# A change to a kernel

A Trainium2 kernel in Tile for eight cores. Each change is traced through the code before it is run; then its result is given, and at the end why.

## The reference

~~~python
import numpy as np
import jax
import jax.numpy as jnp
def _softmax(x, axis=-1):
    return jax.nn.softmax(x, axis=axis)
def _gelu(x):
    return jax.nn.gelu(x, approximate=True)
def _silu(x):
    return jax.nn.silu(x)
def _sigmoid(x):
    return jax.nn.sigmoid(x)
def _layernorm(x, axis=-1, eps=1e-05):
    m = jnp.mean(x, axis=axis, keepdims=True)
    v = jnp.var(x, axis=axis, keepdims=True)
    return (x - m) / jnp.sqrt(v + eps)
def _scatter_add(tgt, idx, src, axis=0):
    return tgt.at[idx].add(src)
def _segment_sum(src, seg, n):
    return jax.ops.segment_sum(src, seg, n)
kernel_name = 'mk_adj_ffn_d1_adj_r2_e09bed'
def setup_float32(seed: int=0):
    np.random.seed(seed)
    _w = jnp.asarray
    def _rec_inputs():
        import jax
        import jax.numpy as jnp
        _gk = jax.random.key(0)
        x = -0.0002928 + 1 * jax.random.normal(jax.random.fold_in(_gk, 1), (128, 128, 256), jnp.float32)
        _a = jax.random.bernoulli(jax.random.fold_in(_gk, 2), 0.0625, (128, 128))
        _a = jnp.logical_or(_a, jnp.swapaxes(_a, -1, -2))
        _a = jnp.logical_or(_a, jnp.eye(128, dtype=bool))
        _af = _a.astype(jnp.float32)
        adj = _af
        return (x, adj)
    x, adj = _rec_inputs()
    def _L0_gnn_setup():
        import jax, jax.numpy as jnp
        import numpy as np
        B, N, D, H = (4, 1024, 256, 8)
        HD = D // H
        key = jax.random.key(0)
        ks = jax.random.split(key, 10)
        x = jax.random.normal(ks[0], (B, N, D), dtype=jnp.float32)
        adj = (jax.random.uniform(ks[1], (N, N)) < 0.1).astype(jnp.float32)
        s = 1.0 / np.sqrt(D)
        Wq = jax.random.normal(ks[2], (D, D), dtype=jnp.float32) * s
        Wk = jax.random.normal(ks[3], (D, D), dtype=jnp.float32) * s
        Wv = jax.random.normal(ks[4], (D, D), dtype=jnp.float32) * s
        Wo = jax.random.normal(ks[5], (D, D), dtype=jnp.float32) * s
        bq = jnp.zeros((D,), jnp.float32)
        bk = jnp.zeros((D,), jnp.float32)
        bv = jnp.zeros((D,), jnp.float32)
        bo = jnp.zeros((D,), jnp.float32)
        return {'x': x, 'adj': adj, 'Wq': Wq, 'bq': bq, 'Wk': Wk, 'bk': bk, 'Wv': Wv, 'bv': bv, 'Wo': Wo, 'bo': bo}
    _L0_gnn_all = _L0_gnn_setup()
    _L0_gnn_in = {k: v for k, v in _L0_gnn_all.items() if k in ('Wq', 'bq', 'Wk', 'bk', 'Wv', 'bv', 'Wo', 'bo')}
    del _L0_gnn_all
    def _L0_ffn_setup():
        import jax, jax.numpy as jnp
        import numpy as np
        NUM_EXPERTS = 8
        TOP_K = 2
        key = jax.random.key(0)
        ks = jax.random.split(key, 5)
        B, N, E, H, X = (8, 1024, 256, 384, NUM_EXPERTS)
        s_in = 0.02
        return {'x': jax.random.normal(ks[0], (B, N, E), dtype=jnp.float32), 'Wg': jax.random.normal(ks[1], (E, X), dtype=jnp.float32) * s_in, 'bg': jnp.zeros((X,), dtype=jnp.float32), 'W1': jax.random.normal(ks[2], (X, E, H), dtype=jnp.float32) * (1.0 / np.sqrt(E)), 'b1': jnp.zeros((X, H), dtype=jnp.float32), 'W2': jax.random.normal(ks[3], (X, H, E), dtype=jnp.float32) * (1.0 / np.sqrt(H)), 'b2': jnp.zeros((X, E), dtype=jnp.float32)}
    _L0_ffn_all = _L0_ffn_setup()
    _L0_ffn_in = {k: v for k, v in _L0_ffn_all.items() if k in ('Wg', 'bg', 'W1', 'b1', 'W2', 'b2')}
    del _L0_ffn_all
    return {'x': x, 'adj': adj, 'L0_gnn_Wq': _L0_gnn_in['Wq'], 'L0_gnn_bq': _L0_gnn_in['bq'], 'L0_gnn_Wk': _L0_gnn_in['Wk'], 'L0_gnn_bk': _L0_gnn_in['bk'], 'L0_gnn_Wv': _L0_gnn_in['Wv'], 'L0_gnn_bv': _L0_gnn_in['bv'], 'L0_gnn_Wo': _L0_gnn_in['Wo'], 'L0_gnn_bo': _L0_gnn_in['bo'], 'L0_ffn_Wg': _L0_ffn_in['Wg'], 'L0_ffn_bg': _L0_ffn_in['bg'], 'L0_ffn_W1': _L0_ffn_in['W1'], 'L0_ffn_b1': _L0_ffn_in['b1'], 'L0_ffn_W2': _L0_ffn_in['W2'], 'L0_ffn_b2': _L0_ffn_in['b2']}
def reference_float32(x, adj, L0_gnn_Wq, L0_gnn_bq, L0_gnn_Wk, L0_gnn_bk, L0_gnn_Wv, L0_gnn_bv, L0_gnn_Wo, L0_gnn_bo, L0_ffn_Wg, L0_ffn_bg, L0_ffn_W1, L0_ffn_b1, L0_ffn_W2, L0_ffn_b2):
    import jax
    import jax.numpy as jnp
    def _L0_gnn_ref(x, adj, Wq, bq, Wk, bk, Wv, bv, Wo, bo):
        import jax, jax.numpy as jnp
        import numpy as np
        B, N, D, H = (4, 1024, 256, 8)
        HD = D // H
        b, n, d = x.shape
        q = (x @ Wq + bq).reshape(b, n, H, HD)
        k = (x @ Wk + bk).reshape(b, n, H, HD)
        v = (x @ Wv + bv).reshape(b, n, H, HD)
        scores = jnp.einsum('bqhd,bkhd->bhqk', q, k) / jnp.sqrt(jnp.float32(HD))
        scores = scores + (1.0 - adj)[None, None, :, :] * -1000000000.0
        attn = jax.nn.softmax(scores, axis=-1)
        out = jnp.einsum('bhqk,bkhd->bqhd', attn, v).reshape(b, n, d)
        return out @ Wo + bo
    def _L0_ffn_ref(x, Wg, bg, W1, b1, W2, b2):
        import jax, jax.numpy as jnp
        import numpy as np
        NUM_EXPERTS = 8
        TOP_K = 2
        scores = jnp.einsum('bne,ex->bnx', x, Wg) + bg
        topk_vals, topk_idx = jax.lax.top_k(scores, TOP_K)
        gates = jax.nn.softmax(topk_vals, axis=-1)
        h = jnp.einsum('bne,xeh->bnxh', x, W1) + b1
        h = jax.nn.gelu(h, approximate=False)
        expert_out = jnp.einsum('bnxh,xhe->bnxe', h, W2) + b2
        onehot = jax.nn.one_hot(topk_idx, NUM_EXPERTS, dtype=x.dtype)
        combine = jnp.einsum('bnk,bnkx->bnx', gates, onehot)
        out = jnp.einsum('bnx,bnxe->bne', combine, expert_out)
        return out
    x = x + _L0_gnn_ref(_layernorm(x, axis=-1), adj, L0_gnn_Wq, L0_gnn_bq, L0_gnn_Wk, L0_gnn_bk, L0_gnn_Wv, L0_gnn_bv, L0_gnn_Wo, L0_gnn_bo)
    x = x + _L0_ffn_ref(_layernorm(x, axis=-1), L0_ffn_Wg, L0_ffn_bg, L0_ffn_W1, L0_ffn_b1, L0_ffn_W2, L0_ffn_b2)
    return x
_drawn_inputs = setup_float32
def setup_float32(seed=0):
    import zlib
    import numpy as np
    out = dict(_drawn_inputs(seed))
    spreads = {'L0_gnn_bq': (0.0, 0.1),
     'L0_gnn_bk': (0.0, 0.1),
     'L0_gnn_bv': (0.0, 0.1),
     'L0_gnn_bo': (0.0, 0.1),
     'L0_ffn_bg': (0.0, 0.1),
     'L0_ffn_b1': (0.0, 0.1),
     'L0_ffn_b2': (0.0, 0.1)}
    factors = {}
    for name, (base, spread) in spreads.items():
        noise = np.random.default_rng([zlib.crc32(name.encode()), seed]).standard_normal(out[name].shape)
        drawn = base * np.exp(spread * noise) if base else spread * noise
        out[name] = jnp.asarray(drawn.astype(out[name].dtype))
    for name, factor in factors.items():
        out[name] = (out[name] * factor).astype(out[name].dtype)
    return out
def setup_inputs():
    return {k: jnp.asarray(v).astype(jnp.bfloat16) for k, v in setup_float32(0).items()}
def reference(**inputs):
    out = reference_float32(**{k: v.astype(jnp.float32) for k, v in inputs.items()})
    return jax.tree.map(lambda v: v.astype(jnp.bfloat16), out)
~~~

## The kernel

This version passes the check below. Lines that stand in the diff are not repeated here, as marked.

~~~python
# ... lines 1 to 14 stand in the diff
    import contextlib
    nc = tc.nc
# ... lines 17 to 72 stand in the diff
        bo_f = cst.tile([128, D], HF, name="bo_f")
        nc.gpsimd.memset(bo_f[:], 0.0)
# ... lines 75 to 93 stand in the diff
            for j in range(n):
                nc.vector.bn_stats(out=stt[:, j, :], in_=src(j))
                nc.vector.bn_aggr(out=mv[:, j, :], in_=stt[:, j, :])
            rs = wk.tile([128, n], F32, name="rs" + nm)
            ve = wk.tile([128, n], F32, name="ve" + nm)
# ... lines 99 to 226 stand in the diff
                cc.remote_dma_broadcast_einops(dst[:], ob[:], remote_sem=recv, repeat="R p j f -> S p R j f")
                cc.wait_inc(recv, 16, acquire=[dst[:]])
# ... lines 229 to 231 stand in the diff
~~~

## The check

Each version is built for the chip and then run in the instruction-level simulator with its race detector on. The run must end, and the outputs must be finite and agree with the reference within bounds. A version can fail by a data race, a semaphore race, a deadlock, NaN or inf, wrong values, a read of memory that it has not written, or a refusal by the build. The simulator fills memory that was never written with NaN and refuses most reads of bytes that still belong to an earlier tile. Tile gives a tile its slot at its first write; tiles of one tag take their slots in the order in which the code first writes them, while other ready work may be reordered; a deadlock over slots is found when the kernel is built. The race detector takes semaphore waits and drains, with what follows from them, as order. Queue order serves between TensorE's matmuls and transposes, except in the row-tile case below; on another engine it does not order a compute instruction's write after an earlier compute instruction's read, whatever the distance. It also counts as data races, when nothing orders them, two engines on one PSUM bank and 32-partition quadrant, reads included; two matmuls from different row tiles of one tiling mode into one bank and quadrant; and two Pool instructions in which different Q7 cores both read or both write the same 16 partitions, the cores being counted from each operand's start partition. A wait on an engine's compute instruction covers its earlier compute instructions. Most reads of SBUF or PSUM bytes last written under another tensor's name are refused, padding included.

## Change 1, to the kernel above

~~~diff
--- before.py
+++ after.py
@@ -1,14 +1,23 @@
 import numpy as np
+import concourse.bass as bass
 from concourse import mybir
 BF = mybir.dt.bfloat16
 HF = mybir.dt.float16
 F32 = mybir.dt.float32
+I32 = mybir.dt.int32
+U32 = mybir.dt.uint32
 ALU = mybir.AluOpType
 AF = mybir.ActivationFunctionType
 AX = mybir.AxisListType
 NB, D, NE, HID = 16, 256, 8, 384
 SCALE = float(1.0 / np.sqrt(32.0))
-DEN_SCALE = 2.0 ** -40
+DEN_SCALE = 2.0 ** -14
+NSEG = 2
+TPS = NB // NSEG
+CAP = TPS * 128
+BS = 256
+NBLK = (2 * CAP - NE) // BS + NE
+ROWS = NE * CAP + BS
 def input_shard_spec():
     return {"x": (("core_a", "core_b", "hbm"), None, None)}
 def kernel(tc, ins, outs):
@@ -17,56 +26,55 @@
     out = outs[0]
     g = lambda n: ins["L0_" + n]
     with contextlib.ExitStack() as st:
+        st.enter_context(nc.allow_low_precision(reason="integer-valued indices and counts"))
         cst = st.enter_context(tc.sbuf_pool(name="cst", bufs=1))
         wk = st.enter_context(tc.sbuf_pool(name="wk", bufs=2))
+        fk = st.enter_context(tc.sbuf_pool(name="fk", bufs=3))
         pt = st.enter_context(tc.psum_pool(name="pt", bufs=1))
-        pm = st.enter_context(tc.psum_pool(name="pm", bufs=3))
-        psc = st.enter_context(tc.psum_pool(name="psc", bufs=1))
+        pm = st.enter_context(tc.psum_pool(name="pm", bufs=7))
         x_sb = cst.tile([128, NB, D], BF, name="x_sb")
         wq = cst.tile([128, 2, D], BF, name="wq")
         wkk = cst.tile([128, 2, D], BF, name="wkk")
         wv = cst.tile([128, 2, D], BF, name="wv")
         wo = cst.tile([128, 2, D], BF, name="wo")
         wg = cst.tile([128, 2, NE], BF, name="wg")
-        w1 = cst.tile([128, NE, 2, HID], BF, name="w1")
-        w2 = cst.tile([128, NE, 3, D], BF, name="w2")
+        w1 = cst.tile([128, NE * 2 * HID], BF, name="w1")
+        w2 = cst.tile([128, NE * 3 * D], BF, name="w2")
         adj = cst.tile([128, 128], BF, name="adj")
-        brow = cst.tile([48, 128], BF, name="brow")
+        brow = cst.tile([8, 128], BF, name="brow")
+        b1r = cst.tile([NE, HID], BF, name="b1r")
+        b2r = cst.tile([NE, D], BF, name="b2r")
         bo_row = cst.tile([1, D], BF, name="bo_row")
         bg_row = cst.tile([128, NE], BF, name="bg_row")
         xr = ins["x"].rearrange("b t d -> t b d")
-        nc.sync.dma_start(out=x_sb[:, 0:4, :], in_=xr[:, 0:4, :])
+        nc.sync.dma_start(out=x_sb[:, 0:2, :], in_=xr[:, 0:2, :])
         nc.scalar.dma_start(out=wq[:], in_=g("gnn_Wq").rearrange("(c p) n -> p c n", p=128))
+        nc.sync.dma_start(out=x_sb[:, 2:4, :], in_=xr[:, 2:4, :])
         nc.scalar.dma_start(out=wkk[:], in_=g("gnn_Wk").rearrange("(c p) n -> p c n", p=128))
-        nc.scalar.dma_start(out=adj[:], in_=ins["adj"][:, :])
-        nc.sync.dma_start(out=wv[:], in_=g("gnn_Wv").rearrange("(c p) n -> p c n", p=128))
         nc.sync.dma_start(out=brow[0:2, :], in_=g("gnn_bq").rearrange("(c p) -> c p", p=128))
         nc.sync.dma_start(out=brow[2:4, :], in_=g("gnn_bk").rearrange("(c p) -> c p", p=128))
         nc.sync.dma_start(out=brow[4:6, :], in_=g("gnn_bv").rearrange("(c p) -> c p", p=128))
-        nc.sync.dma_start(out=brow[6:30, :], in_=g("ffn_b1").rearrange("e (c p) -> (e c) p", p=128))
-        nc.sync.dma_start(out=brow[30:46, :], in_=g("ffn_b2").rearrange("e (c p) -> (e c) p", p=128))
+        nc.scalar.dma_start(out=adj[:], in_=ins["adj"][:, :])
+        nc.scalar.dma_start(out=wv[:], in_=g("gnn_Wv").rearrange("(c p) n -> p c n", p=128))
         nc.scalar.dma_start(out=wo[:], in_=g("gnn_Wo").rearrange("(c p) n -> p c n", p=128))
         nc.sync.dma_start(out=bo_row[:], in_=g("gnn_bo").rearrange("(o n) -> o n", o=1))
         nc.sync.dma_start(out=wg[:], in_=g("ffn_Wg").rearrange("(c p) n -> p c n", p=128))
         nc.gpsimd.dma_start(out=bg_row[:], in_=g("ffn_bg").rearrange("(o n) -> o n", o=1).to_broadcast([128, NE]))
-        for k in range(1, 4):
+        nc.sync.dma_start(out=x_sb[:, 4:8, :], in_=xr[:, 4:8, :])
+        nc.sync.dma_start(out=b2r[:], in_=g("ffn_b2")[:, :])
+        nc.sync.dma_start(out=b1r[:], in_=g("ffn_b1")[:, :])
+        for k in range(2, 4):
             nc.sync.dma_start(out=x_sb[:, 4 * k:4 * k + 4, :], in_=xr[:, 4 * k:4 * k + 4, :])
-        for k in range(2):
-            nc.scalar.dma_start(out=w1[:, 4 * k:4 * k + 4], in_=g("ffn_W1")[4 * k:4 * k + 4].rearrange("e (c p) n -> p e c n", p=128))
-            nc.sync.dma_start(out=w2[:, 4 * k:4 * k + 4], in_=g("ffn_W2")[4 * k:4 * k + 4].rearrange("e (c p) n -> p e c n", p=128))
+        nc.sync.dma_start(out=w1[:].rearrange("p (e c n) -> p e c n", e=NE, c=2), in_=g("ffn_W1").rearrange("e (c p) n -> p e c n", p=128))
+        nc.sync.dma_start(out=w2[:].rearrange("p (e c n) -> p e c n", e=NE, c=3), in_=g("ffn_W2").rearrange("e (c p) n -> p e c n", p=128))
         idh = cst.tile([128, 128], HF, name="idh")
         idb = cst.tile([128, 128], BF, name="idb")
         nc.gpsimd.memset(idb[:], 1.0)
         nc.gpsimd.affine_select(out=idb[:], in_=idb[:], pattern=[[-1, 128]], compare_op=ALU.is_equal,
                                 fill=0.0, base=0, channel_multiplier=1)
         nc.vector.tensor_copy(idh[:], idb[:])
-        b2z = cst.tile([128, NE, D], BF, name="b2z")
-        nc.gpsimd.memset(b2z[:], 0.0)
-        nc.scalar.dma_start(out=b2z[0:1], in_=g("ffn_b2").rearrange("(o e) n -> o e n", o=1))
         mhalf = cst.tile([128, 4], F32, name="mhalf")
         nc.gpsimd.memset(mhalf[:], -0.5)
-        ones_c = cst.tile([128, 32], BF, name="ones_c")
-        nc.gpsimd.memset(ones_c[:], DEN_SCALE)
         row1 = cst.tile([128, 128], HF, name="row1")
         nc.gpsimd.memset(row1[:], 0.0)
         nc.gpsimd.memset(row1[0:1, :], 1.0)
@@ -75,19 +83,48 @@
         mb = cst.tile([128, 128], BF, name="mb")
         big = 1e9 / SCALE
         nc.vector.tensor_scalar(out=mb[:], in0=adj[:], scalar1=big, scalar2=-big, op0=ALU.mult, op1=ALU.add)
-        bT = cst.tile([128, 48], F32, name="bT")
+        ones_h = cst.tile([128, 128], HF, name="ones_h")
+        nc.gpsimd.memset(ones_h[:], 1.0)
+        tri = cst.tile([128, 128], HF, name="tri")
+        nc.gpsimd.affine_select(out=tri[:], in_=ones_h[:], pattern=[[1, 128]], compare_op=ALU.is_gt,
+                                fill=0.0, base=0, channel_multiplier=-1)
+        iota_e = cst.tile([128, NE], F32, name="iota_e")
+        iota_i = cst.tile([128, 64], I32, name="iota_i")
+        nc.gpsimd.iota(iota_i[:, 0:NE], pattern=[[1, NE]], base=0, channel_multiplier=0)
+        nc.vector.tensor_copy(iota_e[:], iota_i[:, 0:NE])
+        iota_b = cst.tile([128, NBLK], F32, name="iota_b")
+        nc.gpsimd.iota(iota_i[:, 8:8 + NBLK], pattern=[[1, NBLK]], base=0, channel_multiplier=0)
+        nc.vector.tensor_copy(iota_b[:], iota_i[:, 8:8 + NBLK])
+        iota_p = cst.tile([128, 1], F32, name="iota_p")
+        nc.gpsimd.iota(iota_i[:, 40:41], pattern=[[1, 1]], base=0, channel_multiplier=1)
+        nc.vector.tensor_copy(iota_p[:], iota_i[:, 40:41])
+        ebase = cst.tile([128, NE], F32, name="ebase")
+        nc.vector.tensor_scalar(out=ebase[:], in0=iota_e[:], scalar1=float(CAP), scalar2=None, op0=ALU.mult)
+        b256 = cst.tile([128, NBLK], F32, name="b256")
+        nc.vector.tensor_scalar(out=b256[:], in0=iota_b[:], scalar1=float(BS), scalar2=None, op0=ALU.mult)
+        i256 = cst.tile([128, CAP // BS], F32, name="i256")
+        nc.vector.tensor_scalar(out=i256[:], in0=iota_b[:, 0:CAP // BS], scalar1=float(BS), scalar2=None, op0=ALU.mult)
+        le8 = cst.tile([128, NE, NE], F32, name="le8")
+        nc.vector.tensor_tensor(out=le8[:], in0=iota_e[:].unsqueeze(1).to_broadcast([128, NE, NE]),
+                                in1=iota_e[:].unsqueeze(2).to_broadcast([128, NE, NE]), op=ALU.is_le)
+        bT = cst.tile([128, 8], F32, name="bT")
         tb = pt.tile([128, 512], BF, name="tb", tag="tp")
-        nc.tensor.transpose(tb[:, 0:46], brow[0:46, :], idb[0:46, 0:46])
-        nc.vector.tensor_copy(bT[:, 0:46], tb[:, 0:46])
+        nc.tensor.transpose(tb[:, 0:6], brow[0:6, :], idb[0:6, 0:6])
+        nc.vector.tensor_copy(bT[:, 0:6], tb[:, 0:6])
         bvT = cst.tile([128, 2], BF, name="bvT")
         nc.vector.tensor_copy(bvT[:], tb[:, 4:6])
         pb = pm.tile([128, 512], F32, name="pb", tag="mm")
         for c in range(2):
             nc.tensor.matmul(pb[0:1, 0:D], bvT[:, c:c + 1], wo[:, c, :], start=(c == 0), stop=(c == 1))
         nc.vector.tensor_tensor(out=bo_f[0:1, :], in0=pb[0:1, 0:D], in1=bo_row[:], op=ALU.add)
-        xn2T = cst.tile([128, 2, NB * 128], HF, name="xn2T")
         x1 = cst.tile([128, NB, D], F32, name="x1")
-        G = cst.tile([128, NB, NE], F32, name="G")
+        oh = cst.tile([128, NB, 2, NE], HF, name="oh")
+        pos = cst.tile([128, NB, 2], F32, name="pos")
+        posi = cst.tile([128, NB, 2], I32, name="posi")
+        gidx = cst.tile([128, NB, 2], I32, name="gidx")
+        gt = cst.tile([128, NB, 2], F32, name="gt")
+        xg = [nc.dram_tensor(f"xg{s}", (ROWS, D), HF) for s in range(NSEG)]
+        yg = [nc.dram_tensor(f"yg{s}", (NBLK * BS, D), HF) for s in range(NSEG)]
         def layernorm_stats(src, n, nm):
             stt = wk.tile([128, n, 6], F32, name="stt" + nm)
             mv = wk.tile([128, n, 2], F32, name="mv" + nm)
@@ -99,128 +136,240 @@
             nc.vector.tensor_scalar(out=ve[:], in0=mv[:, :, 1], scalar1=1e-5, scalar2=None, op0=ALU.add)
             nc.gpsimd.tensor_tensor(out=rs[:], in0=ve[:], in1=mhalf[:, 0:n], op=ALU.pow)
             return mv, rs
-        for q in range(4):
-            mv, rs = layernorm_stats(lambda j: x_sb[:, 4 * q + j, :], 4, "a")
-            xn = wk.tile([128, 4, D], HF, name="xn")
+        acc_prev = [None]
+        def unit(u):
+            t = 2 * u
+            seg = t // TPS
+            mv, rs = layernorm_stats(lambda j: x_sb[:, t + j, :], 2, "a")
+            xn = wk.tile([128, 2, D], HF, name="xn")
+            for j in range(2):
+                nc.vector.tensor_scalar(out=xn[:, j, :], in0=x_sb[:, t + j, :], scalar1=mv[:, j, 0:1],
+                                        scalar2=rs[:, j:j + 1], op0=ALU.subtract, op1=ALU.mult)
+            tp = pt.tile([128, 2, 2, 128], HF, name="tp", tag="tp")
+            for c in range(2):
+                for j in range(2):
+                    nc.tensor.transpose(tp[:, c, j, :], xn[:, j, 128 * c:128 * c + 128], idh[:])
+            xnT = wk.tile([128, 2, 256], HF, name="xnT")
+            nc.vector.tensor_copy(xnT[:], tp[:].rearrange("p c j n -> p c (j n)"))
+            qk = []
+            for w, b0 in ((wq, 0), (wkk, 2)):
+                dst = wk.tile([128, 2, 256], HF, name=f"qk{b0}")
+                ps = pm.tile([128, 2, 256], F32, name="ps", tag="mm")
+                for c in range(2):
+                    for k in range(2):
+                        nc.tensor.matmul(ps[:, c, :], w[:, k, 128 * c:128 * c + 128], xnT[:, k, :], start=(k == 0), stop=(k == 1))
+                for c in range(2):
+                    nc.scalar.activation(dst[:, c, :], ps[:, c, :], AF.Identity, bias=bT[:, b0 + c:b0 + c + 1])
+                qk.append(dst)
+            qT, kT = qk
+            v = wk.tile([128, 2, 8, 33], HF, name="v")
+            nc.gpsimd.memset(v[:, :, :, 32:33], DEN_SCALE)
+            ps = pm.tile([128, 2, D], F32, name="psv", tag="mm")
+            for j in range(2):
+                for k in range(2):
+                    nc.tensor.matmul(ps[:, j, :], xnT[:, k, 128 * j:128 * j + 128], wv[:, k, :],
+                                     start=(k == 0), stop=(k == 1))
+            nc.scalar.copy(v[:, :, :, 0:32], ps[:].rearrange("p j (h d) -> p j h d", h=8))
+            E_ = wk.tile([128, 4, 2, 2, 128], BF, name="E_")
+            scs = []
+            for r in range(4):
+                sc = pm.tile([128, 2, 2, 128], F32, name="sc", tag="mm")
+                scs.append(sc)
+                nc.tensor.matmul(sc[:], mb[:], idb[:].unsqueeze(1).to_broadcast([128, 4, 128]),
+                                 start=True, stop=False, skip_group_check=True)
+            for b in range(2):
+                for c in range(2):
+                    for r in range(4):
+                        nc.tensor.matmul(scs[r][:, b, c, :], kT[32 * r:32 * r + 32, c, 128 * b:128 * b + 128],
+                                         qT[32 * r:32 * r + 32, c, 128 * b:128 * b + 128], start=False,
+                                         stop=(b == 1 and c == 1), skip_group_check=True)
+            for r in range(4):
+                nc.scalar.activation(E_[:, r], scs[r][:], AF.Exp, scale=SCALE)
+            an = wk.tile([128, 2, 8, 32], HF, name="an")
+            for b in range(2):
+                nm = pm.tile([128, 8, 33], F32, name="nm", tag="mm")
+                for c in range(2):
+                    for r in range(4):
+                        h = 4 * c + r
+                        nc.tensor.matmul(nm[:, h, :], E_[:, r, b, c, :], v[:, b, h, :], start=True, stop=True)
+                rec = wk.tile([128, 8], F32, name="rec")
+                nc.vector.reciprocal(rec[:], nm[:, :, 32])
+                nc.vector.scalar_tensor_tensor(out=an[:, b], in0=nm[:, :, 0:32], scalar=DEN_SCALE,
+                                               in1=rec[:].unsqueeze(2).to_broadcast([128, 8, 32]), op0=ALU.mult, op1=ALU.mult)
+            tp = pt.tile([128, 2, 2, 128], HF, name="tpa", tag="tp")
+            for j in range(2):
+                for c in range(2):
+                    nc.tensor.transpose(tp[:, j, c, :], an[:, j, 4 * c:4 * c + 4, :].rearrange("p h d -> p (h d)"), idh[:])
+            aT = wk.tile([128, 2, 2, 128], HF, name="aT")
+            nc.vector.tensor_copy(aT[:], tp[:])
+            xp = pm.tile([128, 2, D], F32, name="xp", tag="mm")
+            for j in range(2):
+                nc.tensor.matmul(xp[:, j, :], idb[:], x_sb[:, t + j, :], start=True, stop=False)
+                nc.tensor.matmul(xp[:, j, :], row1[:], bo_f[:], start=False, stop=False)
+                for c in range(2):
+                    nc.tensor.matmul(xp[:, j, :], aT[:, j, c, :], wo[:, c, :], start=False, stop=(c == 1))
+            nc.scalar.copy(x1[:, t:t + 2, :], xp[:])
+            mv2, rs2 = layernorm_stats(lambda j: xp[:, j, :], 2, "b")
+            xn2 = wk.tile([128, 2, D], HF, name="xn2", bufs=4)
+            for j in range(2):
+                nc.vector.tensor_scalar(out=xn2[:, j, :], in0=x1[:, t + j, :], scalar1=mv2[:, j, 0:1],
+                                        scalar2=rs2[:, j:j + 1], op0=ALU.subtract, op1=ALU.mult)
+            tp = pt.tile([128, 2, 2, 128], HF, name="tp2", tag="tp")
+            for c in range(2):
+                for j in range(2):
+                    nc.tensor.transpose(tp[:, c, j, :], xn2[:, j, 128 * c:128 * c + 128], idh[:])
+            xn2T = wk.tile([128, 2, 256], HF, name="xn2T")
+            nc.vector.tensor_copy(xn2T[:], tp[:].rearrange("p c j n -> p c (j n)"))
+            rp = pm.tile([128, 2, NE], F32, name="rp", tag="mm")
+            for j in range(2):
+                for c in range(2):
+                    nc.tensor.matmul(rp[:, j, :], xn2T[:, c, 128 * j:128 * j + 128], wg[:, c, :],
+                                     start=(c == 0), stop=(c == 1))
+            s = wk.tile([128, 2, NE], F32, name="s")
+            nc.vector.tensor_tensor(out=s[:], in0=rp[:], in1=bg_row[:].unsqueeze(1).to_broadcast([128, 2, NE]), op=ALU.add)
+            mx = wk.tile([128, 2, 8], F32, name="mx")
+            ix = wk.tile([128, 2, 8], U32, name="ix")
+            for j in range(2):
+                nc.vector.max(out=mx[:, j, :], in_=s[:, j, :])
+                nc.vector.max_index(out=ix[:, j, :], in_max=mx[:, j, :], in_values=s[:, j, :])
+            ixf = wk.tile([128, 2, 2], F32, name="ixf")
+            nc.vector.tensor_copy(ixf[:], ix[:, :, 0:2])
+            nc.vector.tensor_tensor(out=oh[:, t:t + 2], in0=iota_e[:].unsqueeze(1).unsqueeze(1).to_broadcast([128, 2, 2, NE]),
+                                    in1=ixf[:].unsqueeze(3).to_broadcast([128, 2, 2, NE]), op=ALU.is_equal)
+            A = wk.tile([128, 2, NE], HF, name="A")
+            nc.vector.tensor_tensor(out=A[:], in0=oh[:, t:t + 2, 0, :], in1=oh[:, t:t + 2, 1, :], op=ALU.add)
+            rk = pm.tile([128, 2, NE], F32, name="rk", tag="mm")
+            first = t % TPS == 0
+            for j in range(2):
+                nc.tensor.matmul(rk[:, j, :], tri[:], A[:, j, :], start=True, stop=(first and j == 0))
+                if not first:
+                    nc.tensor.matmul(rk[:, j, :], ones_h[:], acc_prev[0][:], start=False, stop=(j == 0))
+                if j == 1:
+                    nc.tensor.matmul(rk[:, j, :], ones_h[:], A[:, 0, :], start=False, stop=True)
+            acc = wk.tile([128, NE], HF, name="acc", bufs=3)
+            nc.vector.tensor_tensor(out=acc[:], in0=A[:, 0, :], in1=A[:, 1, :], op=ALU.add)
+            if not first:
+                nc.vector.tensor_tensor(out=acc[:], in0=acc[:], in1=acc_prev[0][:], op=ALU.add)
+            acc_prev[0] = acc
+            rkb = wk.tile([128, 2, NE], F32, name="rkb")
+            nc.vector.tensor_tensor(out=rkb[:], in0=rk[:], in1=ebase[:].unsqueeze(1).to_broadcast([128, 2, NE]), op=ALU.add)
+            tmp = wk.tile([128, 2, 2, NE], F32, name="tmp")
+            nc.vector.tensor_tensor(out=tmp[:], in0=oh[:, t:t + 2], in1=rkb[:].unsqueeze(2).to_broadcast([128, 2, 2, NE]), op=ALU.mult)
+            nc.vector.tensor_reduce(out=pos[:, t:t + 2, :], in_=tmp[:], axis=AX.X, op=ALU.add)
+            nc.vector.tensor_copy(posi[:, t:t + 2, :], pos[:, t:t + 2, :])
+            for j in range(2):
+                for k in range(2):
+                    inst = nc.gpsimd.indirect_dma_start(
+                        out=xg[seg][:, :], out_offset=bass.IndirectOffsetOnAxis(ap=posi[:, t + j, k:k + 1], axis=0),
+                        in_=xn2[:, j, :], in_offset=None)
+                    tc.declare_no_dep(inst.ins, group=f"sc{seg}", reason="scatters write distinct rows")
+                    tc.add_to_no_dep_group(f"sc{seg}", inst.ins)
+            d12 = wk.tile([128, 2], F32, name="d12")
+            nc.vector.tensor_tensor(out=d12[:], in0=mx[:, :, 1], in1=mx[:, :, 0], op=ALU.subtract)
+            ge = wk.tile([128, 2], F32, name="ge")
+            nc.scalar.activation(ge[:], d12[:], AF.Exp)
+            gp = wk.tile([128, 2], F32, name="gp")
+            nc.vector.tensor_scalar(out=gp[:], in0=ge[:], scalar1=1.0, scalar2=None, op0=ALU.add)
+            nc.vector.reciprocal(gt[:, t:t + 2, 0], gp[:])
+            nc.vector.tensor_tensor(out=gt[:, t:t + 2, 1], in0=gt[:, t:t + 2, 0], in1=ge[:], op=ALU.mult)
+            gg = wk.tile([128, 2, 2, NE], F32, name="gg")
+            nc.vector.tensor_tensor(out=gg[:], in0=oh[:, t:t + 2], in1=gt[:, t:t + 2, :].unsqueeze(3).to_broadcast([128, 2, 2, NE]), op=ALU.mult)
+            G = wk.tile([128, 2, NE], HF, name="G")
+            nc.vector.tensor_tensor(out=G[:], in0=gg[:, :, 0, :], in1=gg[:, :, 1, :], op=ALU.add)
+            tg = pt.tile([128, 2, 128], HF, name="tg", tag="tp")
+            for j in range(2):
+                nc.tensor.transpose(tg[0:NE, j, :], G[:, j, :], idh[:])
+            GT = wk.tile([NE, 2, 128], HF, name="GT")
+            nc.vector.tensor_copy(GT[:], tg[0:NE])
+            bp = pm.tile([128, 2, D], F32, name="bp", tag="mm")
+            for j in range(2):
+                nc.tensor.matmul(bp[:, j, :], GT[:, j, :], b2r[:], start=True, stop=True)
+            nc.vector.tensor_tensor(out=x1[:, t:t + 2, :], in0=x1[:, t:t + 2, :], in1=bp[:], op=ALU.add)
+        def table(seg):
+            cp = pm.tile([128, NE], F32, name="cp", tag="mm")
+            nc.tensor.matmul(cp[:], ones_h[:], acc_prev[0][:], start=True, stop=True)
+            n256 = CAP // BS
+            gtm = wk.tile([128, NE, n256], F32, name="gtm")
+            nc.vector.tensor_tensor(out=gtm[:], in0=cp[:].unsqueeze(2).to_broadcast([128, NE, n256]),
+                                    in1=i256[:].unsqueeze(1).to_broadcast([128, NE, n256]), op=ALU.is_gt)
+            nbk = wk.tile([128, NE], F32, name="nbk")
+            nc.vector.tensor_reduce(out=nbk[:], in_=gtm[:], axis=AX.X, op=ALU.add)
+            lm = wk.tile([128, NE, NE], F32, name="lm")
+            nc.vector.tensor_tensor(out=lm[:], in0=le8[:], in1=nbk[:].unsqueeze(1).to_broadcast([128, NE, NE]), op=ALU.mult)
+            ends = wk.tile([128, NE], F32, name="ends")
+            nc.vector.tensor_reduce(out=ends[:], in_=lm[:], axis=AX.X, op=ALU.add)
+            geb = wk.tile([128, NBLK, NE], F32, name="geb")
+            nc.vector.tensor_tensor(out=geb[:], in0=iota_b[:].unsqueeze(2).to_broadcast([128, NBLK, NE]),
+                                    in1=ends[:].unsqueeze(1).to_broadcast([128, NBLK, NE]), op=ALU.is_ge)
+            ebk = wk.tile([128, NBLK], F32, name="ebk")
+            nc.vector.tensor_reduce(out=ebk[:], in_=geb[:], axis=AX.X, op=ALU.add)
+            voff = wk.tile([128, NE], F32, name="voff")
+            nc.vector.tensor_scalar(out=voff[:], in0=nbk[:], scalar1=-float(BS), scalar2=float(CAP), op0=ALU.mult, op1=ALU.add)
+            nc.vector.tensor_tensor(out=geb[:], in0=geb[:], in1=voff[:].unsqueeze(1).to_broadcast([128, NBLK, NE]), op=ALU.mult)
+            off = wk.tile([128, NBLK], F32, name="off")
+            nc.vector.tensor_reduce(out=off[:], in_=geb[:], axis=AX.X, op=ALU.add)
+            nc.vector.tensor_tensor(out=off[:], in0=off[:], in1=b256[:], op=ALU.add)
+            tbl = wk.tile([1, 2, NBLK], I32, name="tbl")
+            nc.vector.tensor_scalar(out=tbl[:, 0, :], in0=off[0:1, :], scalar1=float(NE * CAP), scalar2=None, op0=ALU.min)
+            nc.vector.tensor_scalar(out=tbl[:, 1, :], in0=ebk[0:1, :], scalar1=float(NE - 1), scalar2=768.0, op0=ALU.min, op1=ALU.mult)
+            ohb = wk.tile([NE, NBLK], BF, name="ohb")
+            nc.vector.tensor_scalar(out=ohb[:], in0=ebk[0:NE, :], scalar1=iota_p[0:NE, :], scalar2=None, op0=ALU.is_equal)
+            bps = pm.tile([128, 3, NBLK], F32, name="bps", tag="mm")
+            for c in range(3):
+                nc.tensor.matmul(bps[:, c, :], b1r[:, 128 * c:128 * c + 128], ohb[:], start=True, stop=True)
+            bias = wk.tile([128, 3, NBLK], F32, name="bias")
+            nc.vector.tensor_copy(bias[:], bps[:])
+            dl = wk.tile([128, NE], F32, name="dl")
+            nc.vector.tensor_tensor(out=dl[:], in0=ends[:], in1=nbk[:], op=ALU.subtract)
+            nc.vector.scalar_tensor_tensor(out=dl[:], in0=dl[:], scalar=float(BS), in1=ebase[:], op0=ALU.mult, op1=ALU.subtract)
+            a, b = seg * TPS, (seg + 1) * TPS
+            dm = wk.tile([128, TPS, 2, NE], F32, name="dm")
+            nc.vector.tensor_tensor(out=dm[:], in0=oh[:, a:b], in1=dl[:].unsqueeze(1).unsqueeze(1).to_broadcast([128, TPS, 2, NE]), op=ALU.mult)
+            dr = wk.tile([128, TPS, 2], F32, name="dr")
+            nc.vector.tensor_reduce(out=dr[:], in_=dm[:], axis=AX.X, op=ALU.add)
+            nc.vector.tensor_tensor(out=gidx[:, a:b, :], in0=dr[:], in1=pos[:, a:b, :], op=ALU.add)
+            _, offs = nc.values_load_multi_w_load_instructions(tbl[0:1, 0, :], engines=[mybir.EngineType.SP], min_val=0, max_val=NE * CAP)
+            _, wofs = nc.values_load_multi_w_load_instructions(tbl[0:1, 1, :], engines=[mybir.EngineType.PE], min_val=0, max_val=(NE - 1) * 768)
+            return offs, wofs, bias
+        def block(seg, b, offs, wofs, bias):
+            xb = fk.tile([128, 2, D], HF, name="xb")
+            nc.sync.dma_start(out=xb[:], in_=xg[seg][bass.ds(offs[b], BS), :].rearrange("(j p) d -> p j d", p=128))
+            tp = pt.tile([128, 2, 2, 128], HF, name="tpb", tag="tp")
+            for c in range(2):
+                for j in range(2):
+                    nc.tensor.transpose(tp[:, c, j, :], xb[:, j, 128 * c:128 * c + 128], idh[:])
+            xT = fk.tile([128, 2, 256], HF, name="xT")
+            nc.vector.tensor_copy(xT[:], tp[:].rearrange("p c j n -> p c (j n)"))
+            hT = fk.tile([128, 3, 256], HF, name="hT")
+            for c in range(3):
+                ps = pm.tile([128, 256], F32, name="ps1", tag="mm")
+                for k in range(2):
+                    nc.tensor.matmul(ps[:], w1[:, bass.ds(wofs[b] + (k * HID + 128 * c), 128)], xT[:, k, :],
+                                     start=(k == 0), stop=(k == 1))
+                nc.scalar.activation(hT[:, c, :], ps[:], AF.Gelu, bias=bias[:, c, b:b + 1])
+            yp = pm.tile([128, 2, D], F32, name="yp", tag="mm")
+            for j in range(2):
+                for c in range(3):
+                    nc.tensor.matmul(yp[:, j, :], hT[:, c, 128 * j:128 * j + 128], w2[:, bass.ds(wofs[b] + c * D, D)],
+                                     start=(c == 0), stop=(c == 2))
+            yb = fk.tile([128, 2, D], HF, name="yb")
+            nc.vector.tensor_copy(yb[:], yp[:])
+            nc.sync.dma_start(out=yg[seg][BS * b:BS * b + BS, :].rearrange("(j p) d -> p j d", p=128), in_=yb[:])
+        def combine(q):
+            seg = 4 * q // TPS
+            ob = fk.tile([128, 4, D], BF, name="ob", bufs=4)
             for j in range(4):
-                nc.vector.tensor_scalar(out=xn[:, j, :], in0=x_sb[:, 4 * q + j, :], scalar1=mv[:, j, 0:1],
-                                        scalar2=rs[:, j:j + 1], op0=ALU.subtract, op1=ALU.mult)
-            xnT = wk.tile([128, 2, 512], HF, name="xnT")
-            for c in range(2):
-                tp = pt.tile([128, 512], HF, name="tp", tag="tp")
-                for j in range(4):
-                    nc.tensor.transpose(tp[:, 128 * j:128 * j + 128], xn[:, j, 128 * c:128 * c + 128], idh[:])
-                nc.vector.tensor_copy(xnT[:, c, :], tp[:])
-            qT = wk.tile([128, 2, 512], HF, name="qT")
-            kT = wk.tile([128, 2, 512], HF, name="kT")
-            for w, dst, b0 in ((wq, qT, 0), (wkk, kT, 2)):
-                for c in range(2):
-                    ps = pm.tile([128, 512], F32, name="ps", tag="mm")
-                    for k in range(2):
-                        nc.tensor.matmul(ps[:], w[:, k, 128 * c:128 * c + 128], xnT[:, k, :], start=(k == 0), stop=(k == 1))
-                    nc.scalar.activation(dst[:, c, :], ps[:], AF.Identity, bias=bT[:, b0 + c:b0 + c + 1])
-            v = wk.tile([128, 4, D], HF, name="v")
-            for jj in range(2):
-                ps = pm.tile([128, 2, D], F32, name="psv", tag="mm")
-                for j in range(2):
-                    for k in range(2):
-                        nc.tensor.matmul(ps[:, j, :], xnT[:, k, 128 * (2 * jj + j):128 * (2 * jj + j) + 128], wv[:, k, :],
-                                         start=(k == 0), stop=(k == 1))
-                nc.vector.tensor_copy(v[:, 2 * jj:2 * jj + 2, :], ps[:])
-            for u in range(2):
-                sc = psc.tile([128, 4, 2, 2, 128], F32, name="sc")
-                for r in range(4):
-                    nc.tensor.matmul(sc[:, r, :, :, :], mb[:], idb[:].unsqueeze(1).to_broadcast([128, 4, 128]),
-                                     start=True, stop=False, skip_group_check=True)
-                for b in range(2):
-                    t0 = 128 * (2 * u + b)
-                    for c in range(2):
-                        for r in range(4):
-                            nc.tensor.matmul(sc[:, r, b, c, :], kT[32 * r:32 * r + 32, c, t0:t0 + 128],
-                                             qT[32 * r:32 * r + 32, c, t0:t0 + 128], start=False,
-                                             stop=(b == 1 and c == 1), skip_group_check=True)
-                E_ = wk.tile([128, 4, 2, 2, 128], BF, name="E_")
-                for r in range(4):
-                    nc.scalar.activation(E_[:, r], sc[:, r], AF.Exp, scale=SCALE)
-                den = pm.tile([128, 2, 2, 128], F32, name="den", tag="mm")
-                num = pm.tile([128, 2, 2, 128], F32, name="num", tag="mm")
-                for r in range(4):
-                    nc.tensor.matmul(den[32 * r:32 * r + 32, :, :, :], ones_c[:], E_[:, r], start=True, stop=True)
-                for b in range(2):
-                    for c in range(2):
-                        for r in range(4):
-                            h = c * 4 + r
-                            nc.tensor.matmul(num[32 * r:32 * r + 32, b, c, :], v[:, 2 * u + b, 32 * h:32 * h + 32],
-                                             E_[:, r, b, c, :], start=True, stop=True)
-                rec = wk.tile([128, 2, 2, 128], F32, name="rec")
-                nc.vector.reciprocal(rec[:], den[:])
-                aT = wk.tile([128, 2, 2, 128], HF, name="aT")
-                nc.vector.scalar_tensor_tensor(out=aT[:], in0=num[:], scalar=DEN_SCALE, in1=rec[:], op0=ALU.mult, op1=ALU.mult)
-                xp = pm.tile([128, 2, D], F32, name="xp", tag="mm")
-                for b in range(2):
-                    t = 4 * q + 2 * u + b
-                    nc.tensor.matmul(xp[:, b, :], idb[:], x_sb[:, t, :], start=True, stop=False)
-                    nc.tensor.matmul(xp[:, b, :], row1[:], bo_f[:], start=False, stop=False)
-                    for c in range(2):
-                        nc.tensor.matmul(xp[:, b, :], aT[:, b, c, :], wo[:, c, :], start=False, stop=(c == 1))
-                t = 4 * q + 2 * u
-                nc.scalar.copy(x1[:, t:t + 2, :], xp[:])
-                mv2, rs2 = layernorm_stats(lambda j: xp[:, j, :], 2, "b")
-                xn2 = wk.tile([128, 2, D], HF, name="xn2")
-                for j in range(2):
-                    nc.vector.tensor_scalar(out=xn2[:, j, :], in0=x1[:, t + j, :], scalar1=mv2[:, j, 0:1],
-                                            scalar2=rs2[:, j:j + 1], op0=ALU.subtract, op1=ALU.mult)
-                tp = pt.tile([128, 2, 2, 128], HF, name="tp2", tag="tp")
-                for c in range(2):
-                    for j in range(2):
-                        nc.tensor.transpose(tp[:, c, j, :], xn2[:, j, 128 * c:128 * c + 128], idh[:])
-                nc.vector.tensor_copy(xn2T[:, :, 128 * t:128 * t + 256], tp[:].rearrange("p c j n -> p c (j n)"))
-                rp = pm.tile([128, 2, NE], F32, name="rp", tag="mm")
-                for j in range(2):
-                    for c in range(2):
-                        nc.tensor.matmul(rp[:, j, :], xn2T[:, c, 128 * (t + j):128 * (t + j) + 128], wg[:, c, :],
-                                         start=(c == 0), stop=(c == 1))
-                s = wk.tile([128, 2, NE], F32, name="s")
-                nc.vector.tensor_tensor(out=s[:], in0=rp[:], in1=bg_row[:].unsqueeze(1).to_broadcast([128, 2, NE]), op=ALU.add)
-                mx = wk.tile([128, 2, 8], F32, name="mx")
-                e12 = wk.tile([128, 2, NE], F32, name="e12")
-                rsum = wk.tile([128, 2], F32, name="rsum")
-                for j in range(2):
-                    nc.vector.max(out=mx[:, j, :], in_=s[:, j, :])
-                d12 = wk.tile([128, 2], F32, name="d12")
-                nc.vector.tensor_tensor(out=d12[:], in0=mx[:, :, 1], in1=mx[:, :, 0], op=ALU.subtract)
-                ge = wk.tile([128, 2], F32, name="ge")
-                nc.scalar.activation(ge[:], d12[:], AF.Exp)
-                nc.vector.tensor_scalar(out=rsum[:], in0=ge[:], scalar1=1.0, scalar2=None, op0=ALU.add)
-                nc.vector.reciprocal(rsum[:], rsum[:])
-                nc.vector.tensor_tensor(out=e12[:], in0=s[:], in1=mx[:, :, 0:1].to_broadcast([128, 2, NE]), op=ALU.is_equal)
-                nc.vector.tensor_tensor(out=s[:], in0=s[:], in1=mx[:, :, 1:2].to_broadcast([128, 2, NE]), op=ALU.is_equal)
-                nc.vector.tensor_tensor(out=s[:], in0=s[:], in1=ge[:].unsqueeze(2).to_broadcast([128, 2, NE]), op=ALU.mult)
-                nc.vector.tensor_tensor(out=s[:], in0=s[:], in1=e12[:], op=ALU.add)
-                nc.vector.tensor_tensor(out=G[:, t:t + 2, :], in0=s[:], in1=rsum[:].unsqueeze(2).to_broadcast([128, 2, NE]), op=ALU.mult)
-        for q in range(4):
-            acc = x1[:, 4 * q:4 * q + 4, :]
-            for e in range(NE):
-                hT = wk.tile([128, 3, 512], HF, name="hT")
-                for c in range(3):
-                    ps = pm.tile([128, 512], F32, name="ps1", tag="mm")
-                    for k in range(2):
-                        nc.tensor.matmul(ps[:], w1[:, e, k, 128 * c:128 * c + 128], xn2T[:, k, 512 * q:512 * q + 512],
-                                         start=(k == 0), stop=(k == 1))
-                    nc.scalar.activation(hT[:, c, :], ps[:], AF.Gelu, bias=bT[:, 6 + 3 * e + c:7 + 3 * e + c])
-                for jj in range(2):
-                    yp = pm.tile([128, 2, D], F32, name="yp", tag="mm")
-                    for j in range(2):
-                        t0 = 128 * (2 * jj + j)
-                        nc.tensor.matmul(yp[:, j, :], row1[:], b2z[:, e, :], start=True, stop=False)
-                        for c in range(3):
-                            nc.tensor.matmul(yp[:, j, :], hT[:, c, t0:t0 + 128], w2[:, e, c, :], start=False, stop=(c == 2))
-                    for j in range(2):
-                        t = 4 * q + 2 * jj + j
-                        nc.vector.scalar_tensor_tensor(out=x1[:, t, :], in0=yp[:, j, :], scalar=G[:, t, e:e + 1],
-                                                       in1=x1[:, t, :], op0=ALU.mult, op1=ALU.add)
-            ob = wk.tile([128, 4, D], BF, name="ob")
-            nc.gpsimd.tensor_copy(ob[:], acc)
+                t = 4 * q + j
+                ys = []
+                for k in range(2):
+                    y = fk.tile([128, D], HF, name=f"y{k}")
+                    nc.gpsimd.indirect_dma_start(out=y[:], out_offset=None, in_=yg[seg][:, :],
+                                                 in_offset=bass.IndirectOffsetOnAxis(ap=gidx[:, t, k:k + 1], axis=0))
+                    ys.append(y)
+                nc.vector.scalar_tensor_tensor(out=x1[:, t, :], in0=ys[0][:], scalar=gt[:, t, 0:1], in1=x1[:, t, :],
+                                               op0=ALU.mult, op1=ALU.add)
+                nc.vector.scalar_tensor_tensor(out=ob[:, j, :], in0=ys[1][:], scalar=gt[:, t, 1:2], in1=x1[:, t, :],
+                                               op0=ALU.mult, op1=ALU.add)
             dst = cst.tile([128, 8, 4, D], BF, name=f"ev{q}")
             with tc.collective(replica_groups=[list(range(8))], shared_outs=[dst[:]], sems=1) as cc:
                 (recv,) = cc.sems
@@ -229,3 +378,17 @@
             for r in range(8):
                 eng = nc.sync if r % 2 == 0 else nc.scalar
                 eng.dma_start(out=out[16 * r + 4 * q:16 * r + 4 * q + 4].rearrange("b t d -> t b d"), in_=dst[:, r])
+        for u in range(4):
+            unit(u)
+        tb0 = table(0)
+        for u in range(4, 8):
+            unit(u)
+        for b in range(NBLK):
+            block(0, b, *tb0)
+        tb1 = table(1)
+        for q in range(2):
+            combine(q)
+        for b in range(NBLK):
+            block(1, b, *tb1)
+        for q in range(2, 4):
+            combine(q)
~~~

### Trace

1. The diff, in order.
   - Constants: `DEN_SCALE` becomes 2^-14; `NSEG`, `TPS`, `CAP`, `BS`, `NBLK` and `ROWS` are new.
   - Pools: `fk` (bufs=3) is new, `pm` goes to 7, `psc` goes. `w1` and `w2` become flat; `brow` shrinks to 8 rows; `b1r` and `b2r` are new.
   - Loads are reordered; `b2z` and `ones_c` go.
   - New constants: `ones_h`, `tri`, the iotas, `ebase`, `b256`, `i256`, `le8`.
   - New buffers: `oh`, `pos`, `posi`, `gidx`, `gt`, and the DRAM tensors `xg` and `yg`.
   - `unit(u)`: attention with the denominator as column 33 of `v`, routing, ranks, scatter into `xg`, gates, the `b2` term.
   - `table(seg)`: block offsets, expert of each block, biases, registers.
   - `block`: load of 256 rows from `xg`, FFN, store to `yg`.
   - `combine(q)`: gather from `yg`, sum, broadcast. The driver interleaves them.

2. Numbers. TPS = 16/2 = 8, CAP = 1024, NBLK = 2040//256 + 8 = 15, ROWS = 8*1024 + 256 = 8448. `yg` has 15*256 = 3840 rows. The iota slices are 0:8, 8:23 and 40:41, disjoint within 64 columns, and each is written before its copy.

3. Does PSUM fit? `pt` takes one bank: its largest tile is 2*2*128 fp16 = 1024 bytes. `pm` takes 7, as `ps`, `sc` and `xp` are each 2048 bytes. That makes 8 banks, exactly what the Trainium skill's PSUM page gives.

4. Could the slots deadlock? In a unit, four `sc` tiles are open together, which leaves three slots. Each `sc` is released by its `Exp`, and `nm` follows. `tp`, `tpa`, `tp2` and `tg` are each copied out before the next first write. `acc` has three slots: unit u reads that of u-1, and `table(0)` that of unit 3 before unit 4 continues the rotation. `bias` has two slots, one per table. No cycle shows.

5. Do row tiles meet in a bank? The score matmuls with `kT[32 * r:32 * r + 32, ...]` write `scs[r]`, one tile and so one bank per r. The full-height mask matmul precedes them on TensorE, and its `start=True` covers the whole bank, so the later `start=False` matmuls add to it. In `nm` every matmul starts and stops alone, on its own columns. Clearing bits there keeps the data, and no open partial sum is lost.

6. Is the attention value right? `nm[:, h, 32]` is 2^-14 times the sum of E; `rec` times `DEN_SCALE` cancels that factor. 2^-14 is a normal fp16 value. `memset` fills column 32 and `scalar.copy` columns 0 to 31, so all 33 are written.

7. Ranks. `tri[p, i]` is 1 where i - p > 0. Unit 0, j=0: `tri` alone, start and stop. j=1: `tri`, then `ones_h` on `A[:, 0, :]`. Unit 1 adds `acc_prev`. Unit 4 has t=8 and 8 % 8 == 0, so the count restarts. Then `posi` = 1024e + rank, and the rows are distinct within a segment.

8. Table. Suppose the expert counts begin 300, 200, ... Then `nbk` = 2, 1 and `ends` = 2, 3. Block 1: no `ends` is ≤ 1, so off = 256. Block 2: `ends[0]` ≤ 2, so off = 512 + 1024 - 512 = 1024, the start of expert 1. For a block past the last used one, off is at least 8192 and `min` makes it 8192; 8192 + 256 = 8448 stays in bounds. Weight offset = min(e, 7)*768, which suits both 2*384 and 3*256. `gidx` = pos - 1024e + 256*(ends - nbk) names the matching `yg` row. The indices are sound.

9. Engines. GpSimd's new work is memsets, iotas, `affine_select` and DMAs on SBUF, none on PSUM. The new VectorE operations on `rp`, `rk`, `cp` and `bp` take one PSUM input each. The transposes have fp16 or bf16 outputs of even run length. These close.

10. Who writes the bytes of `xg` before `block` reads them? The creation is `nc.dram_tensor(f"xg{s}", (ROWS, D), HF)`. The only writers are the four `indirect_dma_start` calls per unit, each putting 128 rows at `posi`. Over a segment, 4 units * 4 * 128 = 2048 rows of 8448 get data. No memset or load fills the others; the printed diff has no further write to `xg`.

11. Does a block stay inside the written rows? The load is `in_=xg[seg][bass.ds(offs[b], BS), :]`, always 256 rows. With 300 tokens for expert 0, block 0 reads rows 0 to 255, all written; block 1 reads 256 to 511, of which only 256 to 299 are. Rows 300 to 511 were never written. Fifteen blocks read 15*256 = 3840 row positions per segment, while only 2048 distinct rows exist. Used blocks do not overlap, and every surplus block reads 8192 to 8447, which no scatter can reach since posi < 8192. So for any routing 3840 - 2048 = 1792 row positions hold no written data.

12. Does a later line keep those rows away? `xb` takes all 256 rows, the `tensor.transpose` calls read them, and `xT`, `ps1`, `Gelu`, `yp` and `yb` carry them to `yg`. The columns of `xT` and the partitions of `yp` are per token, so if the transpose merely moves data, the bad rows stay in rows `gidx` never names. The final output could then be finite. The read itself is still made, and its NaN fill passes through compute on the way. The design isolates padding from results, not from the read.

13. Ordering of the scatters. `declare_no_dep` with group `sc0` frees the scatters of one segment from each other; by step 7 their rows are distinct. The block load must still follow all of them. The group's declared subject is scatter against scatter, and no printed line removes the read's dependency. Likewise the gathers from `yg` follow its stores. No race is established.

14. Register loads put 15 values on SP and 15 on PE per segment. The Trainium skill does not say how many registers are available, so nothing is concluded.

15. Weighing. The indices, banks and slots hold. The fault that is met on every schedule is the read of unwritten `xg` rows, by the first partly filled or surplus block of segment 0. It precedes any NaN in compute and any output comparison. The forecast is a failure on a read of never-written memory; the remaining doubt is whether NaN is what gets named instead, or whether only the gathered rows are judged.

Verdict before the run: it reads memory that it has not written, or goes out of bounds (chance of passing: 22 in 100).

### Result

The version produced NaN or inf.

~~~text
concourse.bass_interp.WorkerFailure: Worker process crashed during simulation: 1 (exit code 1), 2 (exit code 1), 3 (exit code 1), 4 (exit code 1), 5 (exit code 1), 6 (exit code 1), 7 (exit code 1), 8 (exit code 1)
Worker 1 raised bass_rust.NonfiniteError: xg0 has 58624 nan elements, 89.453125%
(The other workers' errors are in this exception's `raised`, and on stderr.)
~~~

## Trying a fix

Steps 10 and 11 found this. In xg0, 58624 is 89.453125% of 65536, one load of 256 by 256 values: 229 rows unwritten, 27 scattered. Zeroing xg0 and xg1 before the scatters supplies every row that a partial or surplus block loads.

~~~diff
--- before.py
+++ after.py
@@ -125,4 +125,9 @@
         gt = cst.tile([128, NB, 2], F32, name="gt")
         xg = [nc.dram_tensor(f"xg{s}", (ROWS, D), HF) for s in range(NSEG)]
+        zx = cst.tile([128, D], HF, name="zx")
+        nc.gpsimd.memset(zx[:], 0.0)
+        for s in range(NSEG):
+            nc.sync.dma_start(out=xg[s][:, :].rearrange("(p j) d -> p j d", p=128),
+                              in_=zx[:].unsqueeze(1).to_broadcast([128, ROWS // 128, D]))
         yg = [nc.dram_tensor(f"yg{s}", (NBLK * BS, D), HF) for s in range(NSEG)]
         def layernorm_stats(src, n, nm):
~~~

8448 rows are 128 times 66, so each fill covers its tensor, and padding rows stay finite through the FFN. All 3840 rows of yg are stored by the 15 blocks. The tile zx adds 512 bytes per partition. The risk is the order of fill and scatters: the fills are outside the groups sc0 and sc1, so that dependency should stay. A second hidden fault in gathers or values remains possible. Chance of passing: 77 in 100.

The patched version passed the check.

The run confirms that the scatters can follow both fills and that outputs agree; it was not run on a chip. The patch defines the padding, but `gidx` still names none of those rows, so provided the transposes only move data it mainly quiets the check. It gives up some freedom: the first scatters of each segment wait for a fill. The `xg1` fill was not tested alone.

## Why change 1 failed

The deciding rule is the check's: the simulator fills memory that was never written with NaN, and here it reported that fill at the load of a whole block, whether or not the rows are used later. The earlier kernel had no staging in DRAM: its FFN read `xn2T`, written for all tokens.

On a chip the leftover bytes would stay in rows that `combine` never gathers, provided the transposes only move data, so only the checker objects (not run).

The trace in hindsight. The cause was reached in steps 10 and 11; the report took the form of NaN in `xg0`, where step 15 expected a refused read of never-written memory and left NaN naming as the doubt.

The counts of steps 10 and 11 hold.

Step 12 is false in "its NaN fill passes through compute on the way": the run stopped at the load. Its "if the transpose merely moves data" is a condition that the step did not settle, and the results leave it open.

Step 14 left register supply open; the patched version keeps those loads and passes, as it does the scatter ordering of step 13.

To carry over. When a change stages rows in DRAM by scatter and reads them back in fixed-size blocks, compare the rows written with the rows each block reads, partly filled and surplus blocks included. Padding that no output uses still fails this check if nothing wrote it and a block's load reads it.
